# Gated memory, dual-expert transformer layer and gated latent attention

A Trainium2 kernel in raw Bass, and a series of changes to it. Each change is traced through the code, then its result is given.

The kernel runs four batch elements as two passes of two lanes, A and B, and each lane has its own SBUF buffers and four PSUM banks. In each pass the sync engine loads inputs and weights. The tensor engine does the projections, scores and sums, the scalar engine does the table functions and PSUM copies, the vector engine does masks, norms and residual sums, and gpsimd prepares the value tile `L.v` with zeros and ones. Nearly every hand-over inside a pass is a semaphore count of the form `it * per_pass + k`. Passes are separated by `out_in_dram`, which starts with an increment of 16 per lane and gains 16 when a pass's output has been stored from `L.xn`.

## The inputs

The reference program's inputs, by name, type and shape:

~~~text
x: float32 [4, 256, 256]
ctx_1024: float32 [4, 256, 128]
pos_1xS: int32 [1, 256]
mask_BxS_ik0: int32 [4, 256]
mask_BxS2_bk0: bool [4, 256]
L0_xattn_W_mem: float32 [256, 128]
L0_xattn_W_gate: float32 [256, 512]
L0_xattn_b_gate: float32 [256]
L0_xattn_norm_w: float32 [256]
L1_xattn_ln_in_w: float32 [256]
L1_xattn_ln_post_attn_w: float32 [256]
L1_xattn_ln_post_cross_w: float32 [256]
L1_xattn_v_qkv: float32 [256, 768]
L1_xattn_l_qkv: float32 [256, 768]
L1_xattn_v_dense: float32 [256, 256]
L1_xattn_l_dense: float32 [256, 256]
L1_xattn_cq_w: float32 [256, 128]
L1_xattn_ckv_w: float32 [128, 256]
L1_xattn_cdense_w: float32 [128, 256]
L1_xattn_v_gate: float32 [256, 688]
L1_xattn_v_up: float32 [256, 688]
L1_xattn_v_down: float32 [688, 256]
L1_xattn_l_gate: float32 [256, 688]
L1_xattn_l_up: float32 [256, 688]
L1_xattn_l_down: float32 [688, 256]
L2_xattn_ln_q_g: float32 [256]
L2_xattn_ln_q_b: float32 [256]
L2_xattn_Wq: float32 [256, 1024]
L2_xattn_Wkv: float32 [128, 2048]
L2_xattn_Wo: float32 [1024, 256]
L2_xattn_attn_gate: float32 [1]
L2_xattn_ln_ff_g: float32 [256]
L2_xattn_ln_ff_b: float32 [256]
L2_xattn_W1: float32 [256, 1024]
L2_xattn_W2: float32 [1024, 256]
L2_xattn_ff_gate: float32 [1]
L3_xattn_W_mem: float32 [256, 128]
L3_xattn_W_gate: float32 [256, 512]
L3_xattn_b_gate: float32 [256]
L3_xattn_norm_w: float32 [256]
~~~

## The kernel

This version passes the check below. Parts that the changes do not touch are left out, as marked.

~~~python
from contextlib import ExitStack
import numpy as np
import concourse.bass as bass
from concourse import mybir
F32 = mybir.dt.float32
BF16 = mybir.dt.bfloat16
I32 = mybir.dt.int32
U8 = mybir.dt.uint8
ALU = mybir.AluOpType
ACT = mybir.ActivationFunctionType
AX = mybir.AxisListType
P = 128
B, S, D = 4, 256, 256
C = 128
LANES = 2
PAIRS = B // LANES
DC = D // P
ST = S // P
HEADS = 16
I_PAD = 768
IC = I_PAD // P
INNER = 1024
NC2 = INNER // P
BIG = 2.0 ** 100
SELF, CROSS, LATENT = range(3)
HEAD_DIM = [16, 8, 64]
SCALE = [16 ** -0.5, 8 ** -0.5, 64 ** -0.5]
GROUP = [4, 8, 1]
V_PAD = 56
VROW = V_PAD + HEADS * P
def columns(*sizes):
    at = [0]
    for s in sizes:
        at.append(at[-1] + s)
    return at
GM_MEM, GM_GATE, GM_END = columns(D, 2 * DC * D)
(A_VQKV, A_LQKV, A_VDENSE, A_LDENSE, A_CQ, A_CKV, A_CDENSE, A_END) = columns(
# ... lines 38 to 42 left out
VECTORS = ["L0_xattn_b_gate", "L0_xattn_norm_w", "L1_xattn_ln_in_w", "L1_xattn_ln_post_cross_w",
           "L1_xattn_ln_post_attn_w", "L2_xattn_ln_q_g", "L2_xattn_ln_q_b", "L2_xattn_ln_ff_g",
           "L2_xattn_ln_ff_b", "L3_xattn_b_gate", "L3_xattn_norm_w"]
VEC = {n: DC * i for i, n in enumerate(VECTORS)}
VEC_GATES = DC * len(VECTORS)
VEC_END = VEC_GATES + 2
(K_IDENT, K_ONES, K_ROT, K_HEAD16, K_HEAD8, K_HALF, K_IOTA, K_EPS, K_END) = columns(
    P, P, P, 8, 16, 2, 1, 2)
(T_COS, T_SIN, T_END) = columns(ST * P, ST * P)
(KB_IDENT, KB_CAUSAL, KB_CAUSAL_T, KB_SEL, KB_ONEROW, KB_END) = columns(P, S, S, HEADS * P, P)
class Signal:
    def __init__(self, sem, per_pass):
        self.sem, self.per_pass = sem, per_pass
    def at(self, it, k):
        return self.sem, it * self.per_pass + k
class Steps:
    def __init__(self, engine, raised, it):
        self.engine, self.raised, self.it, self.n = engine, raised, it, 0
    def done(self, instruction):
        self.n += 1
        instruction.then_inc(self.raised.sem, 1)
        self.engine.wait_ge(*self.raised.at(self.it, self.n))
def build(nc, x_d, ctx_d, pos_d, expert_d, keep_row_d, keep_col_d, gm_d, l1a_d, l1m_d, l2q_d, l2f_d,
          vec_d, const_d, constb_d, trig_d, out_d):
    with ExitStack() as stack:
        def sb(name, cols, dt=F32):
            return stack.enter_context(nc.sbuf_tensor(name, [P, cols], dt))
        def signal(name, per_pass=1):
            return Signal(stack.enter_context(nc.semaphore(name)), per_pass)
        gm_w = [sb(f"gm_w{g}", GM_END) for g in range(2)]
        attn_w = sb("attn_w", A_END)
        ffn_w = sb("ffn_w", M_END)
        vec = sb("vec", VEC_END)
        const = sb("const", K_END)
        constb = sb("constb", KB_END, BF16)
        cos = sb("cos", S)
        sin = sb("sin", S)
        tanh_gates = sb("tanh_gates", 2)
        pos_i = sb("pos_i", S, I32)
        weights_in = {n: signal(f"weights_in_{n}") for n in ("gm", "l1a", "l1m", "l2q", "l2f")}
        const_in = signal("const_in")
        onehot_ready = signal("onehot_ready")
        trig_done = signal("trig_done")
        trig_ready = signal("trig_ready")
        tanh_ready = signal("tanh_ready")
        pool_waits = signal("pool_waits")
        vec_step = signal("vec_step", 64)
        act_step = signal("act_step", 58)
        class Lane:
            def __init__(self, t):
                self.t = t
                def s(name, per_pass=1):
                    return signal(f"{name}_{'AB'[t]}", per_pass)
                def m(name, cols, dt=F32):
                    return sb(f"{name}_{'AB'[t]}", cols, dt)
                self.ps = stack.enter_context(nc.psum_tensor(f"ps_{'AB'[t]}", [P, 4, 512], F32))
                self.x = m("x", DC * S)
                self.ctx = m("ctx", S)
                self.kz = m("kz", HEADS * S)
                self.xin = self.kz[:, 0:DC * S]
# ... lines 103 to 113 left out
                self.is_v = m("is_v", S)
                self.keep_col = m("keep_col", ST, U8)
                self.keep_row = m("keep_row", S, U8)
                self.key_bias = m("key_bias", ST)
                self.mask_row = m("mask_row", S, BF16)
# ... lines 119 to 121 left out
                self.stat = m("stat", 8)
                self.inputs_in = s("inputs_in")
                self.out_in_dram = s("out_in_dram", 16)
                self.v_cleared = s("v_cleared", 3)
                self.v_resized = s("v_resized", 2)
                self.masks_ready = s("masks_ready")
# ... lines 128 to 151 left out
                self.v_done = s("v_done", 6)
                self.v_saved = s("v_saved", 6)
                self.k_done = s("k_done", 4)
                self.q2_done = s("q2_done", 4)
# ... lines 156 to 163 left out
                self.probs_ready = s("probs_ready", 48)
                self.pv_done = s("pv_done", 48)
                self.recip_ready = s("recip_ready", 22)
                self.head_out = s("head_out", 22)
# ... lines 168 to 174 left out
            def chunk(self, tile, c, lo=0, hi=S):
                return tile[:, c * S + lo:c * S + hi]
            def half(self, bank, h, lo=0, hi=S):
                return self.ps[:, bank, h * S + lo:h * S + hi]
            def values(self, a, h, kt):
                at = kt * VROW + V_PAD + h * P - HEAD_DIM[a] * (h % GROUP[a])
                return self.v[:, at:at + P]
            def slots(self, kt, lo, width):
                at = kt * VROW + V_PAD
                return self.v[:, at:at + HEADS * P].rearrange("p (h c) -> p h c", c=P)[:, :, lo:lo + width]
        lanes = [Lane(t) for t in range(LANES)]
        def w(tile, at, chunk, lo, hi, width):
            return tile[:, at + chunk * width + lo:at + chunk * width + hi]
        ident = const[:, K_IDENT:K_IDENT + P]
        ones = const[:, K_ONES:K_ONES + P]
        rot = const[:, K_ROT:K_ROT + P]
        identb = constb[:, KB_IDENT:KB_IDENT + P]
        onerow = constb[:, KB_ONEROW:KB_ONEROW + P]
        def sel(h):
            return constb[:, KB_SEL + h * P:KB_SEL + (h + 1) * P]
        GROUP_BASE = [0, 4, 6]
        block = stack.enter_context(nc.Block())
        @block.sync
        def _(sp):
            for L in lanes:
                sp.sem_inc(L.out_in_dram.sem, 16)
            sp.dma_start(const[:], const_d).then_inc(const_in.sem, 16)
            sp.dma_start(constb[:], constb_d.bitcast(BF16)).then_inc(const_in.sem, 16)
            sp.dma_start(lanes[1].big[:, 0:T_END], trig_d).then_inc(const_in.sem, 16)
            sp.dma_start(vec[:], vec_d).then_inc(const_in.sem, 16)
            sp.dma_start(pos_i[:], pos_d.rearrange("a s -> (a s)").partition_broadcast(P))\
                .then_inc(const_in.sem, 16)
            for g in range(2):
                sp.dma_start(gm_w[g][:], gm_d[g]).then_inc(weights_in["gm"].sem, 16)
            with sp.Fori(0, PAIRS) as it:
                for L in lanes:
                    for M in lanes:
                        sp.wait_ge(M.out_in_dram.sem, it * 16 + 16)
                    n = it * LANES + L.t
                    sp.dma_start(L.ctx[:], ctx_d[bass.ds(n, 1)].rearrange("a p n -> (a p) n"))\
                        .then_inc(L.inputs_in.sem, 16)
                    sp.dma_start(L.xin[:], x_d[bass.ds(n, 1)].rearrange("a p n -> (a p) n"))\
                        .then_inc(L.inputs_in.sem, 16)
                    sp.dma_start(L.expert_i[:],
                                 expert_d[bass.ds(n, 1)].rearrange("a s -> (a s)").partition_broadcast(P))\
                        .then_inc(L.inputs_in.sem, 16)
                    sp.dma_start(L.keep_col[:], keep_col_d[bass.ds(n, 1)].bitcast(U8).rearrange("a (p n) -> (a p) n", p=P))\
                        .then_inc(L.inputs_in.sem, 16)
                    sp.dma_start(L.keep_row[0:1, :], keep_row_d[bass.ds(n, 1)].bitcast(U8)).then_inc(L.inputs_in.sem, 16)
                sp.dma_start(attn_w[:], l1a_d).then_inc(weights_in["l1a"].sem, 16)
                sp.dma_start(ffn_w[:], l1m_d).then_inc(weights_in["l1m"].sem, 16)
                for L in lanes:
                    sp.wait_ge(*L.added_done.at(it, 2))
                sp.dma_start(attn_w[:, 0:Q_END], l2q_d).then_inc(weights_in["l2q"].sem, 16)
                for L in lanes:
                    sp.wait_ge(*L.added_done.at(it, 3))
                sp.dma_start(ffn_w[:, 0:F_END], l2f_d).then_inc(weights_in["l2f"].sem, 16)
                for L in lanes:
                    sp.wait_ge(*L.normed.at(it, 7))
                    n = it * LANES + L.t
                    sp.dma_start(out_d[bass.ds(n, 1)].rearrange("a p n -> (a p) n"), L.xn[:])\
                        .then_inc(L.out_in_dram.sem, 16)
            for L in lanes:
                sp.wait_ge(L.out_in_dram.sem, 16 + PAIRS * 16)
        @block.gpsimd
        def _(pool):
            def wait(sem, value):
                pool.wait_ge(sem, value)
                pool.sem_inc(pool_waits.sem, 1)
            with pool.Fori(0, PAIRS) as it:
                for L in lanes:
                    wait(L.out_in_dram.sem, it * 16 + 16)
                    nc.gpsimd.memset(L.v[:], 0.0).then_inc(L.v_cleared.sem, 1)
                    nc.gpsimd.memset(L.max_rows[:], 0.0)
                    nc.gpsimd.memset(L.mask_row[:], 0.0).then_inc(L.v_cleared.sem, 1)
                    wait(L.v_cleared.sem, it * 3 + 2)
                    for kt in range(ST):
                        last = nc.gpsimd.memset(L.slots(kt, 64, HEAD_DIM[SELF]), 1.0)
                    last.then_inc(L.v_cleared.sem, 1)
                for L in lanes:
                    wait(*L.pv_done.at(it, HEADS))
                    for kt in range(ST):
                        nc.gpsimd.memset(L.slots(kt, 8, 8), 0.0)
                        last = nc.gpsimd.memset(L.slots(kt, 72, 8), 0.0)
                    last.then_inc(L.v_resized.sem, 1)
                for L in lanes:
                    wait(*L.pv_done.at(it, 2 * HEADS))
                    for kt in range(ST):
                        last = nc.gpsimd.memset(L.slots(kt, 64, HEAD_DIM[LATENT]), 1.0)
                    last.then_inc(L.v_resized.sem, 1)
        @block.tensor
        def _(pe):
            mm = nc.tensor.matmul
            pe.wait_ge(const_in.sem, 80)
            pe.wait_ge(onehot_ready.sem, 1)
            for half, table in enumerate((T_COS, T_SIN)):
                for c in range(ST):
                    last = mm(lanes[0].half(0, half), lanes[1].big[:, table + c * P:table + (c + 1) * P],
                              lanes[0].chunk(lanes[0].big, c), start=(c == 0), stop=(c == ST - 1))
            last.then_inc(trig_done.sem, 1)
            pe.wait_ge(weights_in["gm"].sem, 32)
            with pe.Fori(0, PAIRS) as it:
                for L in lanes:
                    pe.wait_ge(L.out_in_dram.sem, it * 16 + 16)
                pe.wait_ge(trig_ready.sem, 1)
                def memory_projection(L, g):
                    W = gm_w[g]
                    if g == 0:
                        pe.wait_ge(L.inputs_in.sem, it * 80 + 80)
                    else:
                        pe.wait_ge(*L.added.at(it, 5))
                    for c in range(DC):
                        last = mm(L.half(0, c), W[:, GM_MEM + c * P:GM_MEM + (c + 1) * P], L.ctx[:, 0:S],
                                  start=True, stop=True)
                    last.then_inc(L.mem_done.sem, 1)
                    for kt in range(ST):
                        last = mm(L.half(1, kt), L.ctx[:, kt * P:(kt + 1) * P], W[:, GM_MEM:GM_MEM + D],
                                  start=True, stop=True)
                    last.then_inc(L.mem_done.sem, 1)
                def gm_scores(L, g):
                    x = L.xin if g == 0 else L.x
                    pe.wait_ge(*L.mem_saved.at(it, 2 * g + 1))
                    for qt in range(ST):
                        for c in range(DC):
                            last = mm(L.half(2, qt), L.chunk(x, c, qt * P, (qt + 1) * P),
                                      L.chunk(L.big2, c), start=(c == 0), stop=(c == DC - 1))
                    last.then_inc(L.gm_scores.sem, 1)
                def gm_turn(L, g):
                    pe.wait_ge(*L.gm_probs.at(it, g + 1))
                    for kt in range(ST):
                        for qt in range(ST):
                            last = nc.tensor.transpose(L.half(3, kt, qt * P, (qt + 1) * P),
                                                       L.chunk(L.big, qt, kt * P, (kt + 1) * P), ident)
                    last.then_inc(L.gm_turned.sem, 1)
                def gm_context(L, g):
                    pe.wait_ge(*L.mem_saved.at(it, 2 * g + 2))
                    pe.wait_ge(*L.gm_turned_saved.at(it, g + 1))
                    for c in range(DC):
                        for kt in range(ST):
                            last = mm(L.half(0, c), L.chunk(L.big2, 2 + kt, c * P, (c + 1) * P),
                                      L.chunk(L.big, 2 + kt), start=(kt == 0), stop=(kt == ST - 1))
                    last.then_inc(L.gm_context.sem, 1)
                def gm_gate(L, g):
                    x = L.xin if g == 0 else L.x
                    pe.wait_ge(*L.gm_context_saved.at(it, g + 1))
                    for c in range(DC):
                        for f in range(2 * DC):
                            src = L.chunk(x, f) if f < DC else L.chunk(L.xv, f - DC)
                            last = mm(L.half(1, c), w(gm_w[g], GM_GATE, f, c * P, (c + 1) * P, D), src,
                                      start=(f == 0), stop=(f == 2 * DC - 1))
                    last.then_inc(L.gate_done.sem, 1)
                def sum_squares(L, n):
                    pe.wait_ge(*L.sq_ready.at(it, n + 1))
                    for c in range(DC):
                        last = mm(L.half(2, 0), ones, L.chunk(L.sq, c), start=(c == 0), stop=(c == DC - 1))
                    last.then_inc(L.sumsq_done.sem, 1)
                def layer_norm_sum(L, n):
                    pe.wait_ge(*L.added.at(it, 3 + n))
                    pe.wait_ge(*L.v_saved.at(it, 6))
                    for c in range(DC):
                        last = mm(L.half(3, 0), ones, L.chunk(L.x, c), start=(c == 0), stop=(c == DC - 1))
                    last.then_inc(L.sum_done.sem, 1)
                def self_qkv(L):
                    if L.t == 0:
                        pe.wait_ge(weights_in["l1a"].sem, it * 16 + 16)
                    pe.wait_ge(*L.split.at(it, 1))
                    parts = [(A_VQKV, L.xv, c) for c in range(DC)] + [(A_LQKV, L.xl, c) for c in range(DC)]
                    for m in range(4):
                        for i, (at, src, c) in enumerate(parts):
                            last = mm(L.half(m // 2, m % 2), w(attn_w, at, c, m * P, (m + 1) * P, 3 * D),
                                      L.chunk(src, c), start=(i == 0), stop=(i == 3))
                        if m % 2:
                            last.then_inc(L.qk_done.sem, 1)
# ... lines 348 to 352 left out
                def rotate_halves(L):
                    pe.wait_ge(*L.qk_saved.at(it, 2))
                    for m in range(4):
                        last = mm(L.half(m // 2, m % 2), rot, L.chunk(L.big, m), start=True, stop=True)
                    last.then_inc(L.rot_done.sem, 1)
                def query(L, a, h):
                    if a == SELF:
                        return lambda lo, hi: L.chunk(L.big, 4 + h // 8, lo, hi)
                    return lambda lo, hi: L.chunk(L.big, 0 if a == CROSS else h // 2, lo, hi)
                def scores_for_max(L, a):
                    if a == LATENT:
                        pe.wait_ge(*L.q2_saved.at(it, 4))
                        pe.wait_ge(*L.masks_ready.at(it, 1))
                    for h in range(HEADS):
# ... lines 367 to 370 left out
                        elif h == 0 and a == SELF:
                            pe.wait_ge(*L.v_saved.at(it, 1))
                        bank, q = h % 4, query(L, a, h)
                        if a == SELF:
                            mm(L.ps[:, bank, 0:P], q(0, P), L.chunk(L.kz, h, 0, P), start=True, stop=False)
                            mm(L.ps[:, bank, 0:P], identb, constb[:, KB_CAUSAL + P:KB_CAUSAL + S],
                               start=False, stop=True)
                            mm(L.ps[:, bank, P:P + S], q(P, S), L.chunk(L.kz, h), start=True, stop=False)
                            last = mm(L.ps[:, bank, P:P + S], identb, constb[:, KB_CAUSAL:KB_CAUSAL + S],
                                      start=False, stop=True)
                        else:
# ... lines 382 to 395 left out
                def attend(L, a):
                    def scores(h):
# ... lines 398 to 403 left out
                        for kt in range(ST):
# ... lines 405 to 407 left out
                            if a == SELF:
                                mm(out, identb, constb[:, KB_CAUSAL_T:KB_CAUSAL_T + S - lo],
                                   start=False, stop=False)
                            last = mm(out, sel(h), L.max_rows[:, lo:S], start=False, stop=True)
                        last.then_inc(L.scores_t.sem, 1)
                    def weigh(h):
# ... lines 414 to 418 left out
                        if h == 0:
                            pe.wait_ge(*L.v_saved.at(it, [1, 2, 6][a]))
                            if a > SELF:
                                pe.wait_ge(*L.v_resized.at(it, a))
                        for kt in range(ST):
                            lo = kt * P if a == SELF else 0
                            at = (h % 2) * 512 + kt * S
                            last = mm(L.ps[:, 2 + g % 2, lo:S], L.values(a, h, kt),
                                      L.probs[:, at:at + S - lo],
                                      start=(h % GROUP[a] == 0 and kt == 0),
                                      stop=(h % GROUP[a] == GROUP[a] - 1 and kt == ST - 1))
                        last.then_inc(L.pv_done.sem, 1)
                    for h in range(HEADS + 1):
                        if h < HEADS:
# ... lines 433 to 456 left out
                def cross_dense(L):
                    pe.wait_ge(*L.head_out.at(it, GROUP_BASE[CROSS] + 2))
                    for m in range(DC):
                        last = mm(L.half(0, m), attn_w[:, A_CDENSE + m * P:A_CDENSE + (m + 1) * P],
                                  L.chunk(L.big2, 0), start=True, stop=True)
                    last.then_inc(L.added_done.sem, 1)
# ... lines 463 to 503 left out
                def latent_q(L):
                    pe.wait_ge(*L.normed.at(it, 5))
                    for m in range(NC2):
                        if m % 2 == 0:
                            pe.wait_ge(*L.v_saved.at(it, 3 + m // 2))
                        for c in range(DC):
                            last = mm(L.half(m // 2, m % 2), w(attn_w, Q_WQ, c, m * P, (m + 1) * P, INNER),
# ... lines 511 to 522 left out
                def ffn_up(L):
                    pe.wait_ge(*L.normed.at(it, 6))
                    for m in range(NC2):
                        for c in range(DC):
                            last = mm(L.half(m // 2, m % 2), w(ffn_w, F_W1, c, m * P, (m + 1) * P, INNER),
                                      L.chunk(L.xn, c), start=(c == 0), stop=(c == DC - 1))
                        if m % 2:
                            last.then_inc(L.w1_done.sem, 1)
# ... lines 531 to 538 left out
                def each(stage, *args):
                    for L in lanes:
                        stage(L, *args)
                def gated_memory(g):
                    each(memory_projection, g)
                    each(gm_scores, g)
                    each(gm_turn, g)
                    each(gm_context, g)
                    each(gm_gate, g)
# ... lines 548 to 575 left out
                each(ffn_up)
                each(ffn_down)
                gated_memory(1)
                each(sum_squares, 6)
        @block.scalar
        def _(act):
            fn = nc.scalar.activation
            act.wait_ge(const_in.sem, 80)
            fn(tanh_gates[:], vec[:, VEC_GATES:VEC_GATES + 2], ACT.Tanh).then_inc(tanh_ready.sem, 1)
            act.wait_ge(trig_done.sem, 1)
            fn(cos[:], lanes[0].half(0, 0), ACT.Copy)
            fn(sin[:], lanes[0].half(0, 1), ACT.Copy).then_inc(trig_ready.sem, 1)
            with act.Fori(0, PAIRS) as it:
                step = Steps(act, act_step, it)
                nc.scalar.preload_act_table_set("natural_log_exp_and_others")
                for L in lanes:
                    act.wait_ge(L.out_in_dram.sem, it * 16 + 16)
                def memory_save(L, g):
                    for j in range(2):
                        act.wait_ge(*L.mem_done.at(it, 2 * g + j + 1))
                        fn(L.big2[:, j * 512:(j + 1) * 512], L.ps[:, j, :], ACT.Copy)\
                            .then_inc(L.mem_saved.sem, 1)
                def gm_exp(L, g):
                    act.wait_ge(*L.gm_max.at(it, g + 1))
                    for qt in range(ST):
                        fn(L.chunk(L.big, qt), L.half(2, qt), ACT.Exp, bias=L.stat[:, 2 + qt:3 + qt],
                           scale=D ** -0.5, accum_out=L.stat[:, 4 + qt:5 + qt]).then_inc(L.gm_exp.sem, 1)
                def gm_context_save(L, g):
                    act.wait_ge(*L.gm_context.at(it, g + 1))
                    fn(L.xv[:], L.ps[:, 0, :], ACT.Copy).then_inc(L.gm_context_saved.sem, 1)
                def gm_sigmoid(L, g):
                    bg = VEC[["L0_xattn_b_gate", "L3_xattn_b_gate"][g]]
                    act.wait_ge(*L.gate_done.at(it, g + 1))
                    for c in range(DC):
                        fn(L.chunk(L.xl, c), L.half(1, c), ACT.Sigmoid, bias=vec[:, bg + c:bg + c + 1])\
                            .then_inc(L.gate_saved.sem, 1)
                def rstd(L, n):
                    eps = const[:, K_EPS + (n in (4, 5)):K_EPS + (n in (4, 5)) + 1]
                    act.wait_ge(*L.sumsq_done.at(it, n + 1))
                    step.done(fn(L.rstd[:], L.half(2, 0), ACT.Ln, bias=eps, scale=1.0 / D))
                    fn(L.rstd[:], L.rstd[:], ACT.Exp, scale=-0.5).then_inc(L.rstd_ready.sem, 1)
                def qk_save(L):
                    for j in range(2):
                        act.wait_ge(*L.qk_done.at(it, j + 1))
                        fn(L.big[:, j * 512:(j + 1) * 512], L.ps[:, j, :], ACT.Copy)\
                            .then_inc(L.qk_saved.sem, 1)
                def cross_save(L):
                    act.wait_ge(*L.cross_done.at(it, 1))
                    fn(L.big[:, 0:512], L.ps[:, 0, :], ACT.Copy).then_inc(L.cross_saved.sem, 1)
                def latent_v_save(L):
                    for j in range(4):
                        kt, n = j // 2, j % 2
                        act.wait_ge(*L.v_done.at(it, 3 + j))
                        act.wait_ge(*L.pv_done.at(it, 2 * HEADS))
                        fn(L.slots(kt, 0, 64)[:, n * 8:n * 8 + 8, :],
                           L.ps[:, j, :].rearrange("p (h d) -> p h d", h=8), ACT.Copy)\
                            .then_inc(L.v_saved.sem, 1)
                def latent_q_save(L):
                    for j in range(4):
                        act.wait_ge(*L.q2_done.at(it, j + 1))
                        fn(L.big[:, j * 512:(j + 1) * 512], L.ps[:, j, :], ACT.Copy)\
                            .then_inc(L.q2_saved.sem, 1)
                def max_save(L, a):
                    act.wait_ge(*L.max_turned.at(it, a + 1))
                    act.wait_ge(L.v_cleared.sem, it * 3 + 3)
                    fn(L.max_rows[0:32, :], L.ps[0:32, 3, 0:P].bitcast(BF16), ACT.Copy)\
                        .then_inc(L.max_saved.sem, 1)
                def probabilities(L, a):
                    def exps(h):
                        n = a * HEADS + h
                        act.wait_ge(*L.scores_t.at(it, n + 1))
                        if h >= 2:
                            act.wait_ge(*L.pv_done.at(it, n - 1))
                        dst = L.probs[:, (h % 2) * 512:(h % 2 + 1) * 512]
                        if a == LATENT:
# ... lines 651 to 657 left out
                    def reciprocals(g):
                        r = L.recip[0:64, (g % 2) * S:(g % 2 + 1) * S]
                        act.wait_ge(*L.pv_done.at(it, a * HEADS + (g + 1) * GROUP[a]))
                        if g >= 2:
                            act.wait_ge(*L.head_out.at(it, GROUP_BASE[a] + g - 1))
                        step.done(fn(r, L.ps[64:P, 2 + g % 2, 0:S], ACT.Ln))
                        fn(r, r, ACT.Exp, scale=-1.0).then_inc(L.recip_ready.sem, 1)
# ... lines 665 to 669 left out
                def silu(L):
                    for m in range(IC):
                        act.wait_ge(*L.up_done.at(it, m + 1))
                        if m >= 2:
                            act.wait_ge(*L.hidden.at(it, m - 1))
                        fn(L.probs[:, (m % 2) * 512:(m % 2) * 512 + S], L.half(m % 4, 0), ACT.Silu)\
                            .then_inc(L.silu_ready.sem, 1)
                def gelu(L):
                    for j in range(4):
                        act.wait_ge(*L.w1_done.at(it, j + 1))
                        fn(L.big[:, j * 512:(j + 1) * 512], L.ps[:, j, :], ACT.Gelu)\
                            .then_inc(L.gelu_ready.sem, 1)
                def each(stage, *args):
                    for L in lanes:
                        stage(L, *args)
                def log_exp_table():
                    nc.scalar.preload_act_table_set("natural_log_exp_and_others")
                def gated_memory(g):
                    each(memory_save, g)
                    each(gm_exp, g)
                    each(gm_context_save, g)
                    each(gm_sigmoid, g)
                    log_exp_table()
# ... lines 693 to 717 left out
        def _(dve):
            tt = nc.vector.tensor_tensor
            ts = nc.vector.tensor_scalar
            stt = nc.vector.scalar_tensor_tensor
            dve.wait_ge(const_in.sem, 80)
            for c in range(ST):
                last = ts(lanes[0].chunk(lanes[0].big, c), pos_i[:], const[:, K_IOTA:K_IOTA + 1], float(c * P),
                          ALU.subtract, ALU.is_equal)
            last.then_inc(onehot_ready.sem, 1)
            def lines(tile, n, cols=S):
                return tile.rearrange("p (n s) -> p n s", s=cols)
            def spread(row, n):
                return row.unsqueeze(1).to_broadcast([P, n, S])
            with dve.Fori(0, PAIRS) as it:
                step = Steps(dve, vec_step, it)
                for L in lanes:
                    dve.wait_ge(L.out_in_dram.sem, it * 16 + 16)
                def masks(L):
                    dve.wait_ge(L.inputs_in.sem, it * 80 + 80)
                    step.done(ts(L.sq[:, 0:S], L.expert_i[:], 1.0, None, ALU.is_equal))
                    tt(L.is_v[:, 0:S - 1], L.sq[:, 0:S - 1], L.sq[:, 1:S], ALU.mult)
                    nc.vector.memset(L.is_v[:, S - 1:S], 0.0)
                    ts(L.key_bias[:], L.keep_col[:], 0.0, -BIG * SCALE[LATENT], ALU.is_equal, ALU.mult)
                    dve.wait_ge(L.v_cleared.sem, it * 3 + 3)
                    ins = ts(L.mask_row[0:1, :], L.keep_row[0:1, :], 0.0, -BIG, ALU.is_equal, ALU.mult)
                    ins.then_inc(L.masks_ready.sem, 1)
                    dve.wait_ge(*L.masks_ready.at(it, 1))
                def gm_max(L, g):
                    dve.wait_ge(*L.gm_scores.at(it, g + 1))
                    step.done(nc.vector.tensor_reduce(L.stat[:, 0:2], L.ps[:, 2, :].rearrange(
                        "p (q k) -> p q k", q=ST), AX.X, ALU.max))
                    ts(L.stat[:, 2:4], L.stat[:, 0:2], -D ** -0.5, None, ALU.mult).then_inc(L.gm_max.sem, 1)
                def gm_normalise(L, g):
                    dve.wait_ge(*L.gm_exp.at(it, 2 * g + 2))
                    step.done(nc.vector.reciprocal(L.stat[:, 6:8], L.stat[:, 4:6]))
                    for qt in range(ST):
                        last = ts(L.chunk(L.big, qt), L.chunk(L.big, qt), L.stat[:, 6 + qt:7 + qt], None, ALU.mult)
                    last.then_inc(L.gm_probs.sem, 1)
                def gm_turned_save(L, g):
                    dve.wait_ge(*L.gm_turned.at(it, g + 1))
                    nc.vector.tensor_copy(L.big[:, 512:1024], L.ps[:, 3, :]).then_inc(L.gm_turned_saved.sem, 1)
                def gm_fuse(L, g):
                    x = L.xin if g == 0 else L.x
                    dve.wait_ge(*L.gate_saved.at(it, 2 * g + 2))
                    step.done(tt(L.xl[:], L.xl[:], L.xv[:], ALU.mult))
                    step.done(tt(L.xl[:], L.xl[:], x[:], ALU.add))
                def square(L, src):
                    tt(L.sq[:], src[:], src[:], ALU.mult).then_inc(L.sq_ready.sem, 1)
                def normalise(L, n, src, dst, weight, bias=None):
                    at = VEC[weight]
                    dve.wait_ge(*L.rstd_ready.at(it, n + 1))
                    for c in range(DC):
                        last = stt(out=L.chunk(dst, c), in0=L.chunk(src, c), scalar=vec[:, at + c:at + c + 1],
                                   in1=L.rstd[:], op0=ALU.mult, op1=ALU.mult)
                    if bias:
                        step.done(last)
                        at = VEC[bias]
                        for c in range(DC):
                            last = ts(L.chunk(dst, c), L.chunk(dst, c), vec[:, at + c:at + c + 1], None, ALU.add)
                    last.then_inc(L.normed.sem, 1)
                    dve.wait_ge(*L.normed.at(it, n + 1))
                def split(L, src):
                    step.done(tt(lines(L.xv[:], DC), lines(src, DC), spread(L.is_v[:], DC), ALU.mult))
                    tt(L.xl[:], src, L.xv[:], ALU.subtract).then_inc(L.split.sem, 1)
                def self_values(L):
                    dve.wait_ge(*L.v_done.at(it, 1))
                    dve.wait_ge(L.v_cleared.sem, it * 3 + 3)
                    for kt in range(ST):
                        last = nc.vector.tensor_copy(L.slots(kt, 0, HEAD_DIM[SELF]), L.half(3, kt).rearrange(
                            "p (h d) -> p h d", h=HEADS))
                    last.then_inc(L.v_saved.sem, 1)
                def rotate(L):
                    dve.wait_ge(*L.qk_saved.at(it, 2))
# ... lines 791 to 798 left out
                def keys(L, a):
# ... lines 800 to 803 left out
                    for h in range(HEADS):
# ... lines 805 to 808 left out
                        else:
                            if h % 4 == 0:
                                dve.wait_ge(*L.k_done.at(it, h // 4 + 1))
                            src, mask = L.half(h // 4, h // 2 % 2), K_HALF + h % 2
                        ts(L.chunk(L.kz, h), src, const[:, mask:mask + 1], None, ALU.mult)\
                            .then_inc(L.key_ready.sem, 1)
                def cross_values(L):
                    dve.wait_ge(*L.v_done.at(it, 2))
                    dve.wait_ge(*L.pv_done.at(it, HEADS))
                    for kt in range(ST):
                        last = nc.vector.tensor_copy(
                            L.slots(kt, 0, HEAD_DIM[CROSS]),
                            L.ps[:, 1, kt * P:(kt + 1) * P].rearrange("p (h d) -> p h d", h=HEADS))
                    last.then_inc(L.v_saved.sem, 1)
                def maxima(L, a):
                    for h in range(HEADS):
# ... lines 825 to 839 left out
                def head_outputs(L, a):
                    for g in range(HEADS // GROUP[a]):
                        dve.wait_ge(*L.recip_ready.at(it, GROUP_BASE[a] + g + 1))
                        lo = 64 * (g % 2)
                        tt(L.big2[lo:lo + 64, (g // 2) * S:(g // 2 + 1) * S], L.ps[0:64, 2 + g % 2, 0:S],
                           L.recip[0:64, (g % 2) * S:(g % 2 + 1) * S], ALU.mult).then_inc(L.head_out.sem, 1)
                def split_context(L):
                    dve.wait_ge(*L.head_out.at(it, 4))
                    split(L, L.big2[:, 0:512])
# ... lines 849 to 869 left out
                def centre(L, n):
                    dve.wait_ge(*L.sum_done.at(it, n + 1))
                    for c in range(DC):
                        last = stt(out=L.chunk(L.xl, c), in0=L.half(3, 0), scalar=-1.0 / D, in1=L.chunk(L.x, c),
                                   op0=ALU.mult, op1=ALU.add)
                    step.done(last)
                    square(L, L.xl)
                def each(stage, *args):
                    for L in lanes:
                        stage(L, *args)
                def gated_memory(g):
                    each(gm_max, g)
                    each(gm_normalise, g)
                    each(gm_turned_save, g)
                    for L in lanes:
                        gm_fuse(L, g)
                        square(L, L.xl)
# ... lines 887 to 923 left out
                for L in lanes:
                    normalise(L, 4, L.xl, L.xn, "L2_xattn_ln_q_g", "L2_xattn_ln_q_b")
                each(maxima, LATENT)
                each(head_outputs, LATENT)
                each(add, 3)
                each(centre, 1)
                for L in lanes:
                    normalise(L, 5, L.xl, L.xn, "L2_xattn_ln_ff_g", "L2_xattn_ln_ff_b")
                each(add, 4)
                gated_memory(1)
                for L in lanes:
                    normalise(L, 6, L.xl, L.xn, "L3_xattn_norm_w")
                assert step.n == vec_step.per_pass, step.n
def tables():
    f = np.float32
    dim = HEAD_DIM[SELF]
    inv = (f(1.0) / np.power(f(10000.0), np.arange(0, dim, 2, dtype=f) / f(dim))).astype(f)
    freqs = np.outer(np.arange(S, dtype=f), inv).astype(f)
    emb = np.concatenate([freqs, freqs], axis=-1)
    rows = np.arange(P)
    const = np.zeros((P, K_END), f)
    const[:, K_IDENT:K_IDENT + P] = np.eye(P)
    const[:, K_ONES:K_ONES + P] = 1.0
    for r in range(P):
        j = r % dim
        const[r + dim // 2 if j < dim // 2 else r - dim // 2, K_ROT + r] = -1.0 if j < dim // 2 else 1.0
    trig = np.zeros((P, T_END), f)
    for at, table in ((T_COS, np.cos(emb)), (T_SIN, np.sin(emb))):
        spread = table[:, rows % dim]
        for c in range(ST):
            trig[:, at + c * P:at + (c + 1) * P] = spread[c * P:(c + 1) * P]
    const[rows, K_HEAD16 + rows // 16] = 1.0
    const[rows, K_HEAD8 + rows // 8] = 1.0
    const[rows, K_HALF + rows // 64] = 1.0
    const[:, K_IOTA] = rows
    const[:, K_EPS] = 1e-6
    const[:, K_EPS + 1] = 1e-5
    b = np.zeros((P, KB_END), f)
    b[:, KB_IDENT:KB_IDENT + P] = np.eye(P)
    b[:, KB_CAUSAL + P:KB_CAUSAL + S] = np.where(rows[None, :] > rows[:, None], -BIG, 0.0)
    b[:, KB_CAUSAL_T:KB_CAUSAL_T + P] = np.where(rows[:, None] > rows[None, :], -BIG, 0.0)
    for h in range(HEADS):
        b[h, KB_SEL + h * P:KB_SEL + (h + 1) * P] = -1.0
        b[16 + h, KB_SEL + h * P:KB_SEL + (h + 1) * P] = -1.0
    b[0, KB_ONEROW:KB_ONEROW + P] = 1.0
    return const, (b.view(np.uint32) >> 16).astype(np.uint16), trig
def kernel(**inputs):
    import concourse.bacc as _bacc
    from concourse.bass_utils import run_bass_kernel_spmd as _run
    a = {k: np.asarray(v) for k, v in inputs.items()}
    def chunks(m):
        k = m.shape[0] // P
        return m.reshape(k, P, m.shape[1]).transpose(1, 0, 2).reshape(P, k * m.shape[1])
    def padded(m, rows, cols):
        out = np.zeros((rows, cols), m.dtype)
        out[:m.shape[0], :m.shape[1]] = m
        return out
    def pack(*parts):
        return np.ascontiguousarray(np.concatenate(parts, axis=1))
    one = "L1_xattn_"
    two = "L2_xattn_"
    const, constb, trig = tables()
    arrays = {
        "x": np.ascontiguousarray(a["x"].transpose(0, 2, 1).reshape(B, DC, P, S)
                                  .transpose(0, 2, 1, 3).reshape(B, P, DC * S)),
        "ctx": np.ascontiguousarray(a["ctx_1024"].transpose(0, 2, 1)),
        "pos": np.ascontiguousarray(a["pos_1xS"]),
        "expert": np.ascontiguousarray(a["mask_BxS_ik0"]),
        "keep_row": np.ascontiguousarray(a["mask_BxS2_bk0"]).view(np.uint32),
        "keep_col": np.ascontiguousarray(
            a["mask_BxS2_bk0"].reshape(B, ST, P).transpose(0, 2, 1)).reshape(B, S).view(np.uint32),
        "gm": np.stack([pack(a[f"L{n}_xattn_W_mem"].T, chunks(a[f"L{n}_xattn_W_gate"].T)) for n in (0, 3)]),
        "l1a": pack(chunks(a[one + "v_qkv"]), chunks(a[one + "l_qkv"]), chunks(a[one + "v_dense"]),
                    chunks(a[one + "l_dense"]), chunks(a[one + "cq_w"]), a[one + "ckv_w"],
                    a[one + "cdense_w"]),
        "l1m": pack(*[chunks(padded(a[one + n], D, I_PAD)) for n in ("v_gate", "l_gate", "v_up", "l_up")],
                    *[chunks(padded(a[one + n], I_PAD, D)) for n in ("v_down", "l_down")]),
        "l2q": pack(chunks(a[two + "Wq"]), a[two + "Wkv"]),
        "l2f": pack(chunks(a[two + "Wo"]), chunks(a[two + "W1"]), chunks(a[two + "W2"])),
        "vec": pack(*[a[n].reshape(DC, P).T for n in VECTORS],
                    *[np.broadcast_to(a[two + n].reshape(1, 1), (P, 1)) for n in ("attn_gate", "ff_gate")]),
        "const": const,
        "constb": constb,
        "trig": trig,
    }
    nc = _bacc.Bacc("TRN2", target_bir_lowering=False, num_devices=1)
    args = [nc.dram_tensor(f"in_{n}", v.shape, mybir.dt.from_np(v.dtype), kind="ExternalInput").ap()
            for n, v in arrays.items()]
    args.append(nc.dram_tensor("out_0", (B, P, DC * S), F32, kind="ExternalOutput").ap())
    build(nc, *args)
    r = _run(nc, [{f"in_{n}": v for n, v in arrays.items()}], core_ids=[0])
    got = r.results[0]["out_0"]
    return got.reshape(B, P, DC, S).transpose(0, 3, 2, 1).reshape(B, S, D)
~~~

## The check

Each version is built for the chip and then run in the instruction-level simulator with its race detector on. The run must end, and the outputs must be finite and agree with the reference within bounds. A version can fail by a data race (a PSUM bank conflict among them), a semaphore race, a deadlock, NaN or inf, wrong values, a read of memory that it has not written, or a refusal by the build. The simulator fills memory that was never written with NaN and refuses most reads of bytes that still belong to an earlier tile.

## Change 1, to the kernel above

~~~diff
--- before.py
+++ after.py
@@ -56,12 +56,12 @@
     def at(self, it, k):
         return self.sem, it * self.per_pass + k
 class Steps:
-    def __init__(self, engine, raised, it):
-        self.engine, self.raised, self.it, self.n = engine, raised, it, 0
+    def __init__(self, engine, signal, it):
+        self.engine, self.signal, self.it, self.n = engine, signal, it, 0
     def done(self, instruction):
         self.n += 1
-        instruction.then_inc(self.raised.sem, 1)
-        self.engine.wait_ge(*self.raised.at(self.it, self.n))
+        instruction.then_inc(self.signal.sem, 1)
+        self.engine.wait_ge(*self.signal.at(self.it, self.n))
 def build(nc, x_d, ctx_d, pos_d, expert_d, keep_row_d, keep_col_d, gm_d, l1a_d, l1m_d, l2q_d, l2f_d,
           vec_d, const_d, constb_d, trig_d, out_d):
     with ExitStack() as stack:
@@ -199,7 +199,7 @@
             for L in lanes:
                 sp.sem_inc(L.out_in_dram.sem, 16)
             sp.dma_start(const[:], const_d).then_inc(const_in.sem, 16)
-            sp.dma_start(constb[:], constb_d.bitcast(BF16)).then_inc(const_in.sem, 16)
+            sp.dma_start(constb[:], constb_d).then_inc(const_in.sem, 16)
             sp.dma_start(lanes[1].big[:, 0:T_END], trig_d).then_inc(const_in.sem, 16)
             sp.dma_start(vec[:], vec_d).then_inc(const_in.sem, 16)
             sp.dma_start(pos_i[:], pos_d.rearrange("a s -> (a s)").partition_broadcast(P))\
@@ -235,7 +235,7 @@
                     sp.dma_start(out_d[bass.ds(n, 1)].rearrange("a p n -> (a p) n"), L.xn[:])\
                         .then_inc(L.out_in_dram.sem, 16)
             for L in lanes:
-                sp.wait_ge(L.out_in_dram.sem, 16 + PAIRS * 16)
+                sp.wait_ge(L.out_in_dram.sem, PAIRS * 16)
         @block.gpsimd
         def _(pool):
             def wait(sem, value):
@@ -935,6 +935,7 @@
                     normalise(L, 6, L.xl, L.xn, "L3_xattn_norm_w")
                 assert step.n == vec_step.per_pass, step.n
 def tables():
+    import ml_dtypes
     f = np.float32
     dim = HEAD_DIM[SELF]
     inv = (f(1.0) / np.power(f(10000.0), np.arange(0, dim, 2, dtype=f) / f(dim))).astype(f)
@@ -966,7 +967,7 @@
         b[h, KB_SEL + h * P:KB_SEL + (h + 1) * P] = -1.0
         b[16 + h, KB_SEL + h * P:KB_SEL + (h + 1) * P] = -1.0
     b[0, KB_ONEROW:KB_ONEROW + P] = 1.0
-    return const, (b.view(np.uint32) >> 16).astype(np.uint16), trig
+    return const, b.astype(ml_dtypes.bfloat16), trig
 def kernel(**inputs):
     import concourse.bacc as _bacc
     from concourse.bass_utils import run_bass_kernel_spmd as _run
~~~

The change renames a field of `Steps`, passes `constb` from the host as bfloat16 without the `bitcast`, and makes the final wait of the sync engine on `out_in_dram` ask for `PAIRS * 16`. Two things are to be checked: whether the bfloat16 array from `tables` fits the `constb` tile bit for bit, and whether the final wait on `out_in_dram` covers the last pass's store from `L.xn`.

`tables` fills `b` with 0, 1, -1 and `-BIG`, where `BIG = 2.0 ** 100`. Each of these is zero or a signed power of two, so the low 16 bits of its float32 pattern are zero. Rounding with `astype(ml_dtypes.bfloat16)` therefore gives the same bits as the old shift. The tile `constb` is `BF16` with `KB_END` columns, and so is the array, so the copy needs neither a view nor a cast. In `Steps` only a field name differs.

Each lane's `out_in_dram` begins at 16 through `sp.sem_inc(L.out_in_dram.sem, 16)`. `PAIRS` is 2, so the first pass's store raises it to 32 and the second's to 48. The closing wait now asks for `PAIRS * 16` = 32, a count that the first store already reached. The loop waits `it * 16 + 16` also stop at 32.

The Trainium skill's page "DMA: Bandwidth & Descriptors" says that only a transfer's full increment shows that its data has landed. No line waits for 48, so on both lanes the program ends with the last store from `L.xn` unordered.

Verdict: it fails with a semaphore race.

Result: the version failed with a semaphore race.

~~~text
SemaphoreRace: The program ends on core 0 but no engine of the core is ordered after these semaphore increments. Wait for each on core 0 before the program ends (a plain Pool drain also waits for Pool's own DMAs):
  semaphore $114 out_in_dram_A: SP (I-139) (incremented it to 48)
  semaphore $166 out_in_dram_B: SP (I-141) (incremented it to 48)
~~~

## Change 2, to the kernel above

~~~diff
--- before.py
+++ after.py
@@ -56,12 +56,12 @@
     def at(self, it, k):
         return self.sem, it * self.per_pass + k
 class Steps:
-    def __init__(self, engine, raised, it):
-        self.engine, self.raised, self.it, self.n = engine, raised, it, 0
+    def __init__(self, engine, signal, it):
+        self.engine, self.signal, self.it, self.n = engine, signal, it, 0
     def done(self, instruction):
         self.n += 1
-        instruction.then_inc(self.raised.sem, 1)
-        self.engine.wait_ge(*self.raised.at(self.it, self.n))
+        instruction.then_inc(self.signal.sem, 1)
+        self.engine.wait_ge(*self.signal.at(self.it, self.n))
 def build(nc, x_d, ctx_d, pos_d, expert_d, keep_row_d, keep_col_d, gm_d, l1a_d, l1m_d, l2q_d, l2f_d,
           vec_d, const_d, constb_d, trig_d, out_d):
     with ExitStack() as stack:
@@ -199,7 +199,7 @@
             for L in lanes:
                 sp.sem_inc(L.out_in_dram.sem, 16)
             sp.dma_start(const[:], const_d).then_inc(const_in.sem, 16)
-            sp.dma_start(constb[:], constb_d.bitcast(BF16)).then_inc(const_in.sem, 16)
+            sp.dma_start(constb[:], constb_d).then_inc(const_in.sem, 16)
             sp.dma_start(lanes[1].big[:, 0:T_END], trig_d).then_inc(const_in.sem, 16)
             sp.dma_start(vec[:], vec_d).then_inc(const_in.sem, 16)
             sp.dma_start(pos_i[:], pos_d.rearrange("a s -> (a s)").partition_broadcast(P))\
@@ -243,7 +243,7 @@
                 pool.sem_inc(pool_waits.sem, 1)
             with pool.Fori(0, PAIRS) as it:
                 for L in lanes:
-                    wait(L.out_in_dram.sem, it * 16 + 16)
+                    wait(L.out_in_dram.sem, it * 16)
                     nc.gpsimd.memset(L.v[:], 0.0).then_inc(L.v_cleared.sem, 1)
                     nc.gpsimd.memset(L.max_rows[:], 0.0)
                     nc.gpsimd.memset(L.mask_row[:], 0.0).then_inc(L.v_cleared.sem, 1)
@@ -935,6 +935,7 @@
                     normalise(L, 6, L.xl, L.xn, "L3_xattn_norm_w")
                 assert step.n == vec_step.per_pass, step.n
 def tables():
+    import ml_dtypes
     f = np.float32
     dim = HEAD_DIM[SELF]
     inv = (f(1.0) / np.power(f(10000.0), np.arange(0, dim, 2, dtype=f) / f(dim))).astype(f)
@@ -966,7 +967,7 @@
         b[h, KB_SEL + h * P:KB_SEL + (h + 1) * P] = -1.0
         b[16 + h, KB_SEL + h * P:KB_SEL + (h + 1) * P] = -1.0
     b[0, KB_ONEROW:KB_ONEROW + P] = 1.0
-    return const, (b.view(np.uint32) >> 16).astype(np.uint16), trig
+    return const, b.astype(ml_dtypes.bfloat16), trig
 def kernel(**inputs):
     import concourse.bacc as _bacc
     from concourse.bass_utils import run_bass_kernel_spmd as _run
~~~

The change renames a field of `Steps`, passes `constb` from the host as bfloat16 without the `bitcast`, and lowers the first `out_in_dram` wait of the gpsimd loop to `it * 16`. Two things are to be checked: whether that wait keeps the memsets of `L.v` and `L.max_rows` behind the previous pass's last reads, and whether the new host array matches the `constb` tile in dtype and values.

`sp.sem_inc(L.out_in_dram.sem, 16)` puts each lane's count at 16 before any store. Pool's wait `it * 16` asks for 0 in the first pass and 16 in the second, so in the second pass it holds nothing. Pool's last work in the first pass is `nc.gpsimd.memset(L.slots(kt, 64, HEAD_DIM[LATENT]), 1.0)`, whose only signal is `v_resized`. Pool never waits on `v_resized`. It then loops straight to `nc.gpsimd.memset(L.v[:], 0.0)`, which covers the same columns of lane A.

The Trainium skill's page "GPSIMD Engine Reference" says that an instruction's completion does not hold back the next Pool instruction. The kernel itself waits on `v_cleared` or `pv_done` between its other overlapping memsets, and here there is no such wait. The chip is harmed as well: `weigh` for `LATENT` starts only after `v_resized` reaches 2, so the zeros can reach `L.v` before the tensor engine has read it.

The host array is sound. It holds only 0, ±1 and `-BIG`, all exact in bfloat16, and matches the `BF16` tile. The second pass's clearing of `L.v` stays unordered.

Verdict: it fails with a data race.

Result: the version failed with a data race.

~~~text
RaceCondition: Single-core race (core 0)
WRITE(v_A) without proper synchronization with prior op WRITE(v_A) which is Pool instruction #23, but this WRITE is only synchronized with Pool instructions through #22.
Prior Instruction I-197 :  PL Memset out=[dt.float32@v_A_set+120:[[4208, 128], [128, 16], [1, 64]]] mode=Const constant=1065353216 
Current Instruction I-157 :  PL Memset out=[dt.float32@v_A_set:[[4208, 128], [1, 4208]]] mode=Const constant=0  update:S[v_cleared_A]++1
~~~

## Change 3, to the kernel above

~~~diff
--- before.py
+++ after.py
@@ -56,12 +56,12 @@
     def at(self, it, k):
         return self.sem, it * self.per_pass + k
 class Steps:
-    def __init__(self, engine, raised, it):
-        self.engine, self.raised, self.it, self.n = engine, raised, it, 0
+    def __init__(self, engine, signal, it):
+        self.engine, self.signal, self.it, self.n = engine, signal, it, 0
     def done(self, instruction):
         self.n += 1
-        instruction.then_inc(self.raised.sem, 1)
-        self.engine.wait_ge(*self.raised.at(self.it, self.n))
+        instruction.then_inc(self.signal.sem, 1)
+        self.engine.wait_ge(*self.signal.at(self.it, self.n))
 def build(nc, x_d, ctx_d, pos_d, expert_d, keep_row_d, keep_col_d, gm_d, l1a_d, l1m_d, l2q_d, l2f_d,
           vec_d, const_d, constb_d, trig_d, out_d):
     with ExitStack() as stack:
@@ -196,10 +196,8 @@
         block = stack.enter_context(nc.Block())
         @block.sync
         def _(sp):
-            for L in lanes:
-                sp.sem_inc(L.out_in_dram.sem, 16)
             sp.dma_start(const[:], const_d).then_inc(const_in.sem, 16)
-            sp.dma_start(constb[:], constb_d.bitcast(BF16)).then_inc(const_in.sem, 16)
+            sp.dma_start(constb[:], constb_d).then_inc(const_in.sem, 16)
             sp.dma_start(lanes[1].big[:, 0:T_END], trig_d).then_inc(const_in.sem, 16)
             sp.dma_start(vec[:], vec_d).then_inc(const_in.sem, 16)
             sp.dma_start(pos_i[:], pos_d.rearrange("a s -> (a s)").partition_broadcast(P))\
@@ -209,7 +207,7 @@
             with sp.Fori(0, PAIRS) as it:
                 for L in lanes:
                     for M in lanes:
-                        sp.wait_ge(M.out_in_dram.sem, it * 16 + 16)
+                        sp.wait_ge(M.out_in_dram.sem, it * 16)
                     n = it * LANES + L.t
                     sp.dma_start(L.ctx[:], ctx_d[bass.ds(n, 1)].rearrange("a p n -> (a p) n"))\
                         .then_inc(L.inputs_in.sem, 16)
@@ -218,9 +216,9 @@
                     sp.dma_start(L.expert_i[:],
                                  expert_d[bass.ds(n, 1)].rearrange("a s -> (a s)").partition_broadcast(P))\
                         .then_inc(L.inputs_in.sem, 16)
-                    sp.dma_start(L.keep_col[:], keep_col_d[bass.ds(n, 1)].bitcast(U8).rearrange("a (p n) -> (a p) n", p=P))\
+                    sp.dma_start(L.keep_col[:], keep_col_d[bass.ds(n, 1)].rearrange("a p n -> (a p) n"))\
                         .then_inc(L.inputs_in.sem, 16)
-                    sp.dma_start(L.keep_row[0:1, :], keep_row_d[bass.ds(n, 1)].bitcast(U8)).then_inc(L.inputs_in.sem, 16)
+                    sp.dma_start(L.keep_row[0:1, :], keep_row_d[bass.ds(n, 1)]).then_inc(L.inputs_in.sem, 16)
                 sp.dma_start(attn_w[:], l1a_d).then_inc(weights_in["l1a"].sem, 16)
                 sp.dma_start(ffn_w[:], l1m_d).then_inc(weights_in["l1m"].sem, 16)
                 for L in lanes:
@@ -235,7 +233,7 @@
                     sp.dma_start(out_d[bass.ds(n, 1)].rearrange("a p n -> (a p) n"), L.xn[:])\
                         .then_inc(L.out_in_dram.sem, 16)
             for L in lanes:
-                sp.wait_ge(L.out_in_dram.sem, 16 + PAIRS * 16)
+                sp.wait_ge(L.out_in_dram.sem, PAIRS * 16)
         @block.gpsimd
         def _(pool):
             def wait(sem, value):
@@ -243,7 +241,7 @@
                 pool.sem_inc(pool_waits.sem, 1)
             with pool.Fori(0, PAIRS) as it:
                 for L in lanes:
-                    wait(L.out_in_dram.sem, it * 16 + 16)
+                    wait(L.out_in_dram.sem, it * 16)
                     nc.gpsimd.memset(L.v[:], 0.0).then_inc(L.v_cleared.sem, 1)
                     nc.gpsimd.memset(L.max_rows[:], 0.0)
                     nc.gpsimd.memset(L.mask_row[:], 0.0).then_inc(L.v_cleared.sem, 1)
@@ -275,7 +273,7 @@
             pe.wait_ge(weights_in["gm"].sem, 32)
             with pe.Fori(0, PAIRS) as it:
                 for L in lanes:
-                    pe.wait_ge(L.out_in_dram.sem, it * 16 + 16)
+                    pe.wait_ge(L.out_in_dram.sem, it * 16)
                 pe.wait_ge(trig_ready.sem, 1)
                 def memory_projection(L, g):
                     W = gm_w[g]
@@ -589,7 +587,7 @@
                 step = Steps(act, act_step, it)
                 nc.scalar.preload_act_table_set("natural_log_exp_and_others")
                 for L in lanes:
-                    act.wait_ge(L.out_in_dram.sem, it * 16 + 16)
+                    act.wait_ge(L.out_in_dram.sem, it * 16)
                 def memory_save(L, g):
                     for j in range(2):
                         act.wait_ge(*L.mem_done.at(it, 2 * g + j + 1))
@@ -731,7 +729,7 @@
             with dve.Fori(0, PAIRS) as it:
                 step = Steps(dve, vec_step, it)
                 for L in lanes:
-                    dve.wait_ge(L.out_in_dram.sem, it * 16 + 16)
+                    dve.wait_ge(L.out_in_dram.sem, it * 16)
                 def masks(L):
                     dve.wait_ge(L.inputs_in.sem, it * 80 + 80)
                     step.done(ts(L.sq[:, 0:S], L.expert_i[:], 1.0, None, ALU.is_equal))
@@ -935,6 +933,7 @@
                     normalise(L, 6, L.xl, L.xn, "L3_xattn_norm_w")
                 assert step.n == vec_step.per_pass, step.n
 def tables():
+    import ml_dtypes
     f = np.float32
     dim = HEAD_DIM[SELF]
     inv = (f(1.0) / np.power(f(10000.0), np.arange(0, dim, 2, dtype=f) / f(dim))).astype(f)
@@ -966,7 +965,7 @@
         b[h, KB_SEL + h * P:KB_SEL + (h + 1) * P] = -1.0
         b[16 + h, KB_SEL + h * P:KB_SEL + (h + 1) * P] = -1.0
     b[0, KB_ONEROW:KB_ONEROW + P] = 1.0
-    return const, (b.view(np.uint32) >> 16).astype(np.uint16), trig
+    return const, b.astype(ml_dtypes.bfloat16), trig
 def kernel(**inputs):
     import concourse.bacc as _bacc
     from concourse.bass_utils import run_bass_kernel_spmd as _run
@@ -989,9 +988,9 @@
         "ctx": np.ascontiguousarray(a["ctx_1024"].transpose(0, 2, 1)),
         "pos": np.ascontiguousarray(a["pos_1xS"]),
         "expert": np.ascontiguousarray(a["mask_BxS_ik0"]),
-        "keep_row": np.ascontiguousarray(a["mask_BxS2_bk0"]).view(np.uint32),
+        "keep_row": np.ascontiguousarray(a["mask_BxS2_bk0"]).view(np.uint8),
         "keep_col": np.ascontiguousarray(
-            a["mask_BxS2_bk0"].reshape(B, ST, P).transpose(0, 2, 1)).reshape(B, S).view(np.uint32),
+            np.ascontiguousarray(a["mask_BxS2_bk0"]).view(np.uint8).reshape(B, ST, P).transpose(0, 2, 1)),
         "gm": np.stack([pack(a[f"L{n}_xattn_W_mem"].T, chunks(a[f"L{n}_xattn_W_gate"].T)) for n in (0, 3)]),
         "l1a": pack(chunks(a[one + "v_qkv"]), chunks(a[one + "l_qkv"]), chunks(a[one + "v_dense"]),
                     chunks(a[one + "l_dense"]), chunks(a[one + "cq_w"]), a[one + "ckv_w"],
~~~

The change drops the initial `sem_inc` of `out_in_dram`, lowers every wait on it by 16, passes the masks as uint8 and `constb` as bfloat16 without bitcasts, and renames a `Steps` field. Two things are to be checked: whether every `out_in_dram` wait names the count reached without the initial increment, and whether `keep_row` and `keep_col` reach their tiles in the layout that `masks` reads.

Without the `sem_inc`, each lane's `out_in_dram` is 0 at the start, 16 once the first pass's store has landed and 32 after the second's. The sync, gpsimd, tensor, scalar and vector loops all wait for `it * 16`. That is 0 in the first pass, where no earlier store exists, and 16 in the second, which only the first store supplies. That store is issued after `L.normed.at(it, 7)`, so reuse of `L.xn` and `L.v` stays behind it. The closing wait `PAIRS * 16` is 32, the sum of both stores.

A mask row holds `S` = 256 one-byte flags. `keep_row` keeps the shape `(B, S)` as uint8, and `keep_row_d[bass.ds(n, 1)]` is one row for `L.keep_row[0:1, :]`. In `keep_col`, element `[b, p, n]` is flag `n * 128 + p`. The rearrangement `"a p n -> (a p) n"` puts it at partition `p`, column `n` of a tile with `ST` = 2 columns, which is the layout `key_bias` has in `masks`.

The values of `constb` are 0, ±1 and `-BIG`, exact in bfloat16, and the tile is `BF16`. The `Steps` change is a name only.

Verdict: it passes the check.

Result: the version passed the check.

## Change 4, on top of change 3

~~~diff
--- before.py
+++ after.py
@@ -85,7 +85,6 @@
         trig_done = signal("trig_done")
         trig_ready = signal("trig_ready")
         tanh_ready = signal("tanh_ready")
-        pool_waits = signal("pool_waits")
         vec_step = signal("vec_step", 64)
         act_step = signal("act_step", 58)
         class Lane:
@@ -232,31 +231,28 @@
                     n = it * LANES + L.t
                     sp.dma_start(out_d[bass.ds(n, 1)].rearrange("a p n -> (a p) n"), L.xn[:])\
                         .then_inc(L.out_in_dram.sem, 16)
-            for L in lanes:
-                sp.wait_ge(L.out_in_dram.sem, PAIRS * 16)
+                for L in lanes:
+                    sp.wait_ge(L.out_in_dram.sem, it * 16 + 16)
         @block.gpsimd
         def _(pool):
-            def wait(sem, value):
-                pool.wait_ge(sem, value)
-                pool.sem_inc(pool_waits.sem, 1)
             with pool.Fori(0, PAIRS) as it:
                 for L in lanes:
-                    wait(L.out_in_dram.sem, it * 16)
+                    pool.wait_ge(L.out_in_dram.sem, it * 16)
                     nc.gpsimd.memset(L.v[:], 0.0).then_inc(L.v_cleared.sem, 1)
                     nc.gpsimd.memset(L.max_rows[:], 0.0)
                     nc.gpsimd.memset(L.mask_row[:], 0.0).then_inc(L.v_cleared.sem, 1)
-                    wait(L.v_cleared.sem, it * 3 + 2)
+                    pool.wait_ge(L.v_cleared.sem, it * 3 + 2)
                     for kt in range(ST):
                         last = nc.gpsimd.memset(L.slots(kt, 64, HEAD_DIM[SELF]), 1.0)
                     last.then_inc(L.v_cleared.sem, 1)
                 for L in lanes:
-                    wait(*L.pv_done.at(it, HEADS))
+                    pool.wait_ge(*L.pv_done.at(it, HEADS))
                     for kt in range(ST):
                         nc.gpsimd.memset(L.slots(kt, 8, 8), 0.0)
                         last = nc.gpsimd.memset(L.slots(kt, 72, 8), 0.0)
                     last.then_inc(L.v_resized.sem, 1)
                 for L in lanes:
-                    wait(*L.pv_done.at(it, 2 * HEADS))
+                    pool.wait_ge(*L.pv_done.at(it, 2 * HEADS))
                     for kt in range(ST):
                         last = nc.gpsimd.memset(L.slots(kt, 64, HEAD_DIM[LATENT]), 1.0)
                     last.then_inc(L.v_resized.sem, 1)
~~~

The change moves the closing `out_in_dram` waits of the sync engine into its loop as `it * 16 + 16`, and removes `pool_waits`, so that gpsimd calls `pool.wait_ge` directly. Two things are to be checked: whether each gpsimd memset stays ordered after its wait without the increment of `pool_waits`, and whether the in-loop waits cover both lanes' last store before the kernel ends.

In the version it starts from, `wait` was a `pool.wait_ge` followed by an increment of `pool_waits`, and no printed line waits on `pool_waits`. Each `pool.wait_ge` now stands at the same place with the same semaphore and value, in Pool's own stream ahead of its memsets. `it * 3 + 2` on `v_cleared` is reached only when the memsets of `L.v` and `L.mask_row` have both completed, so the ones in `L.slots(kt, 64, HEAD_DIM[SELF])` follow the zeros. `pv_done` at `HEADS` and `2 * HEADS` still means that the `SELF` and `CROSS` products have read `L.v` before their columns are rewritten.

On the sync engine the `for L in lanes` that waits for `normed` 7 issues both stores of the pass, and then the new loop waits for `it * 16 + 16` on each lane. With no initial increment the count is 16 after the first trip's store and 32 after the second's, exactly the values 16 and 32 asked for. Both stores are issued before either wait, so no wait blocks its own supply. The last trip's 32 is each lane's total, so both final stores have landed when the program ends.

Verdict: it passes the check.

Result: the version passed the check.

## Change 5, on top of change 3

~~~diff
--- before.py
+++ after.py
@@ -196,6 +196,8 @@
         block = stack.enter_context(nc.Block())
         @block.sync
         def _(sp):
+            for L in lanes:
+                sp.sem_inc(L.out_in_dram.sem, 16)
             sp.dma_start(const[:], const_d).then_inc(const_in.sem, 16)
             sp.dma_start(constb[:], constb_d).then_inc(const_in.sem, 16)
             sp.dma_start(lanes[1].big[:, 0:T_END], trig_d).then_inc(const_in.sem, 16)
~~~

The change adds an increment of 16 to each lane's `out_in_dram` at the start of the sync engine's program and leaves all waits as they are. Two things are to be checked: whether each engine's `it * 16` wait holds the second pass until the first pass's output is stored, and whether the final wait for `PAIRS * 16` covers the last store from `L.xn`.

`sp.sem_inc(L.out_in_dram.sem, 16)` now runs before any store, and the stores of the two passes take each lane's count from 16 to 32 and then to 48. The loop waits `it * 16` ask for 0 and 16, and the increment alone supplies 16. No engine's second-pass wait on `out_in_dram` therefore depends on a store.

Pool crosses first, because it leaves the first pass after `pv_done` reaches `2 * HEADS` on both lanes and it has written ones into `L.slots(kt, 64, HEAD_DIM[LATENT])`. It then issues `nc.gpsimd.memset(L.v[:], 0.0)` over the same columns of lane A. The ones are signalled only by `v_resized`, on which Pool does not wait, so nothing but queue position separates two overlapping writes. `weigh` for `LATENT` reads `L.v` after `v_resized` 2, so on a chip the zeros can also overtake those reads.

The closing wait `PAIRS * 16` is 32, which the first pass's store reaches, so the last store at 48 is not covered. That second fault lies at the program's end, while the write to `L.v` is met on entering the second pass.

Verdict: it fails with a data race.

Result: the version failed with a data race.

~~~text
RaceCondition: Single-core race (core 0)
WRITE(v_A) without proper synchronization with prior op WRITE(v_A) which is Pool instruction #23, but this WRITE is only synchronized with Pool instructions through #22.
Prior Instruction I-187 :  PL Memset out=[dt.float32@v_A_set+120:[[4208, 128], [128, 16], [1, 64]]] mode=Const constant=1065353216 
Current Instruction I-147 :  PL Memset out=[dt.float32@v_A_set:[[4208, 128], [1, 4208]]] mode=Const constant=0  update:S[v_cleared_A]++1
~~~

## Change 6, on top of change 3

~~~diff
--- before.py
+++ after.py
@@ -196,6 +196,8 @@
         block = stack.enter_context(nc.Block())
         @block.sync
         def _(sp):
+            for L in lanes:
+                sp.sem_inc(L.out_in_dram.sem, 16)
             sp.dma_start(const[:], const_d).then_inc(const_in.sem, 16)
             sp.dma_start(constb[:], constb_d).then_inc(const_in.sem, 16)
             sp.dma_start(lanes[1].big[:, 0:T_END], trig_d).then_inc(const_in.sem, 16)
@@ -241,7 +243,7 @@
                 pool.sem_inc(pool_waits.sem, 1)
             with pool.Fori(0, PAIRS) as it:
                 for L in lanes:
-                    wait(L.out_in_dram.sem, it * 16)
+                    wait(L.out_in_dram.sem, it * 16 + 16)
                     nc.gpsimd.memset(L.v[:], 0.0).then_inc(L.v_cleared.sem, 1)
                     nc.gpsimd.memset(L.max_rows[:], 0.0)
                     nc.gpsimd.memset(L.mask_row[:], 0.0).then_inc(L.v_cleared.sem, 1)
@@ -273,7 +275,7 @@
             pe.wait_ge(weights_in["gm"].sem, 32)
             with pe.Fori(0, PAIRS) as it:
                 for L in lanes:
-                    pe.wait_ge(L.out_in_dram.sem, it * 16)
+                    pe.wait_ge(L.out_in_dram.sem, it * 16 + 16)
                 pe.wait_ge(trig_ready.sem, 1)
                 def memory_projection(L, g):
                     W = gm_w[g]
~~~

The change adds an initial increment of 16 to each lane's `out_in_dram` and raises the gpsimd and tensor engines' loop waits on it to `it * 16 + 16`. Two things are to be checked: whether the sync engine's final wait for `PAIRS * 16` covers the last stores, and whether the `it * 16` waits of the sync, scalar and vector engines protect buffers such as `L.xn` from the next pass.

Each lane's `out_in_dram` is 16 after the new `sem_inc`, 32 after the first pass's store and 48 after the second's. The sync engine's closing wait is still `PAIRS * 16` = 32. The first store already brings the count there, so this wait passes while the second pass's store from `L.xn` is in flight. The highest value named anywhere else is `it * 16 + 16` with `it` = 1, on gpsimd and the tensor engine, again 32. No line on any engine asks for 48, on either lane.

The sync, scalar and vector waits of `it * 16` ask for 16 in the second pass and hold nothing, yet buffers inside the loop are kept apart. The sync engine reloads inputs after `normed` 7 of both lanes. The scalar engine's first copy waits on `mem_done`, and the vector engine's `normalise` waits on `rstd_ready`, which follows `sumsq_done`. Both trace back to the tensor engine, which waits for 32. So `L.xn` is rewritten only after the first store has landed, and gpsimd's 32 guards `L.v`.

The uncovered events are the final increments of `out_in_dram` on both lanes: the program ends without any engine being ordered behind them.

Verdict: it fails with a semaphore race.

Result: the version failed with a semaphore race.

~~~text
SemaphoreRace: The program ends on core 0 but no engine of the core is ordered after these semaphore increments. Wait for each on core 0 before the program ends (a plain Pool drain also waits for Pool's own DMAs):
  semaphore $114 out_in_dram_A: SP (I-129) (incremented it to 48)
  semaphore $166 out_in_dram_B: SP (I-131) (incremented it to 48)
~~~
